# A change to a kernel

A Trainium2 kernel in Tile. Each change is traced through the code before it is run; then its result is given, and at the end why.

## The inputs

From the reference program:

~~~python
kernel_name = 'mk_macaron_d2_jaxref_r4_8c5c6d'
~~~

The reference program's inputs, by name, type and shape:

~~~text
L0_attn_x: float32 [8, 512, 256]
L0_attn_wq: float32 [256, 256]
L0_attn_wk: float32 [256, 256]
L0_attn_wv: float32 [256, 256]
L0_attn_in_proj_w: float32 [768, 256]
L0_attn_in_proj_b: float32 [768]
L0_attn_out_w: float32 [256, 256]
L0_attn_out_b: float32 [256]
L0_ffn_Wg: float32 [256, 8]
L0_ffn_W1: float32 [8, 256, 1024]
L0_ffn_b1: float32 [8, 1024]
L0_ffn_W2: float32 [8, 1024, 256]
L0_ffn_b2: float32 [8, 256]
L1_attn_w_q: float32 [16, 256, 64]
L1_attn_w_k: float32 [16, 256, 64]
L1_attn_w_v: float32 [16, 256, 64]
L1_attn_w_o: float32 [1024, 256]
L1_ffn_gate_w: float32 [16, 256]
L1_ffn_w1: float32 [16, 256, 128]
L1_ffn_w2: float32 [16, 128, 256]
L1_ffn_w3: float32 [16, 256, 128]
L1_ffn_ws1: float32 [256, 256]
L1_ffn_ws2: float32 [256, 256]
L1_ffn_ws3: float32 [256, 256]
~~~

## The kernel

This version passes the check below. Parts that the changes do not touch are left out, as marked.

~~~python
from contextlib import ExitStack
import numpy as np
import concourse.bass as bass
import concourse.tile as tile
from concourse import mybir
from concourse.masks import make_identity
F32 = mybir.dt.float32
BF16 = mybir.dt.bfloat16
I32 = mybir.dt.int32
AF = mybir.ActivationFunctionType
ALU = mybir.AluOpType
AX = mybir.AxisListType
# ... lines 13 to 16 left out
P = 128
B, S, D = 8, 512, 256
NT = B * S
TT = NT // P
DC = D // P
QT = S // P
# ... lines 23 to 28 left out
NEG = -1.0e30
H1, DK1 = 16, 64
# ... lines 31 to 34 left out
CH = 512
def bc(ap, axis, n):
    shape = list(ap.shape)
    shape.insert(axis, n)
    return ap.unsqueeze(axis).to_broadcast(shape)
class Kernel:
    def __init__(self, ctx, tc, w):
        self.tc, self.nc, self.w = tc, tc.nc, w
        nc = self.nc
        self.const = const = ctx.enter_context(tc.tile_pool(name="const", bufs=1))
# ... lines 45 to 52 left out
        self.ident = const.tile([P, P], F32, name="ident")
# ... lines 54 to 84 left out
        self.before = const.tile([P, P], F32, name="before")
# ... lines 86 to 90 left out
    def clear(self, zero, part, parts):
        a, b = SLOTS * part // parts, SLOTS * (part + 1) // parts
        for rows in (self.slots_d, self.ys_d):
            rows = rows.rearrange("(j p) d -> p j d", p=P)
            self.nc.sync.dma_start(out=rows[:, a:b, :], in_=bc(zero, 1, b - a))
    def ln_tiles(self, pool):
        return pool.tile([P, TT, 2], F32, name="mv"), pool.tile([P, TT], F32, name="rstd")
    def ln_stats(self, pool):
        stats = self.ln_tiles(pool)
# ... lines 100 to 102 left out
    def ln_range(self, pool, stats, t0, n):
        self.ln_moments(pool, stats, t0, n)
        self.ln_finish(pool, stats, t0, n)
    def ln_moments(self, pool, stats, t0, n):
        nc, mv = self.nc, stats[0]
        for t in range(t0, t0 + n):
            st = pool.tile([P, 6], F32, name="bn", bufs=4)
            nc.vector.bn_stats(st, self.x[:, t, :])
            nc.vector.bn_aggr(mv[:, t, :], st)
    def ln_finish(self, pool, stats, t0, n):
        nc = self.nc
        mv, rstd = stats
        ts = slice(t0, t0 + n)
        y = pool.tile([P, n], F32, name=f"y{n}", bufs=2)
        nc.vector.tensor_scalar(y, mv[:, ts, 1], EPS, None, ALU.add)
        nc.scalar.activation(y, y, AF.Sqrt)
        nc.vector.reciprocal(y, y)
        u = pool.tile([P, n], F32, name=f"u{n}", bufs=2)
        nc.vector.tensor_tensor(u, y, y, ALU.mult)
        nc.vector.scalar_tensor_tensor(u, mv[:, ts, 1], EPS, u, ALU.add, ALU.mult)
        nc.vector.tensor_scalar(u, u, -0.5, 1.5, ALU.mult, ALU.add)
        nc.vector.tensor_tensor(rstd[:, ts], u, y, ALU.mult)
    def ln_apply(self, stats, g, xn, xnT, psum, tag, bufs):
        nc = self.nc
        mv, rstd = stats
# ... lines 128 to 134 left out
            tp = psum.tile([P, CH], F32, name="tp", tag=tag, bufs=bufs)
# ... lines 136 to 138 left out
    def evict(self, out, in_, n):
        if n % 2:
            self.nc.scalar.copy(out, in_)
        else:
            self.nc.vector.tensor_copy(out, in_)
    def ffn0(self, n, beside):
        with ExitStack() as ctx:
            E = mybir.EngineType
            with self.tc.manual_schedule(engines={E.PE, E.DVE, E.Activation, E.Pool}):
                self._ffn0(ctx, n, beside)
    def _ffn0(self, ctx, n, beside):
        nc, tc, w = self.nc, self.tc, self.w
        pool = ctx.enter_context(tc.tile_pool(name=f"f0_{n}", bufs=1))
        work = ctx.enter_context(tc.tile_pool(name=f"f0w_{n}", bufs=2))
        psum = ctx.enter_context(tc.tile_pool(name=f"f0p_{n}", bufs=2, space=PSUM))
# ... lines 154 to 170 left out
        lg = psum.tile([P, TT, E0], F32, name="lg", tag="rt", bufs=1)
        stats = mv, rstd = self.ln_tiles(pool)
        xns, xnTs = {}, {}
        def rows(g):
            xn = xns[g] = work.tile([P, QT, D], F32, name="xn", bufs=3)
# ... lines 176 to 181 left out
        def columns(g):
            xnT = xnTs[g] = work.tile([P, DC, CH], F32, name="xnT", bufs=2)
            for c in range(DC):
                tp = psum.tile([P, CH], F32, name="tp", tag="tp")
# ... lines 186 to 226 left out
        sp = psum.tile([P, 2, P], F32, name="sp", tag="tp")
# ... lines 228 to 266 left out
        sums = pool.tile([P, 2], F32, name="sums")
# ... lines 268 to 273 left out
        more = psum.tile([P, 2], F32, name="more", tag="psI", bufs=1)
# ... lines 275 to 330 left out
        ex = {}
        def gather(e):
            for h in range(ST // QT):
                t = ex[e, h] = work.tile([P, QT, WD], F32, name="ex", bufs=3)
# ... lines 335 to 347 left out
                tp = psum.tile([P, CH], F32, name="tp", tag="tp")
# ... lines 349 to 405 left out
    def reload(self, groups):
        rows = self.acc_d.rearrange("(t p) d -> p t d", p=P)
# ... lines 408 to 410 left out
    def attn0_weights(self, pool):
# ... lines 412 to 416 left out
        first = [load(x, D) for x in ("wqT", "wkT", "wvT")]
# ... lines 418 to 428 left out
    def _attn0(self, ctx, weights):
        nc, tc, w = self.nc, self.tc, self.w
        pool = ctx.enter_context(tc.tile_pool(name="a0", bufs=1))
        work = ctx.enter_context(tc.tile_pool(name="a0w", bufs=2))
        psum = ctx.enter_context(tc.tile_pool(name="a0p", bufs=1, space=PSUM))
        NC = H0 // 4
        N = B * NC
        G = N * QT
        LEAD = 6
        first, cos, sin, second, bqk = weights
# ... lines 439 to 464 left out
        wide = []
# ... lines 466 to 471 left out
        stats = self.ln_tiles(pool)
# ... lines 473 to 485 left out
        def based(b):
            rows = self.x[:, b * QT : b * QT + QT, :]
            nc.gpsimd.tensor_tensor(rows, rows, bc(bo, 1, QT), ALU.add)
        def normal(b):
            def run():
                mv, rstd = stats
                st = seq[b] = {}
                xn = st["xn"] = work.tile([P, QT, D], F32, name="xn", bufs=1)
                st["xnT"] = work.tile([P, DC, CH], F32, name="xnT")
                for i in range(QT):
                    t = b * QT + i
                    nc.vector.tensor_scalar(
                        xn[:, i, :], self.x[:, t, :], mv[:, t, 0:1], rstd[:, t : t + 1],
                        ALU.subtract, ALU.mult,
                    )
                if b > 1:
                    based(b)
            return run
        def turned(b, c):
            def run():
                st = seq[b]
                tp = bank("tp")
                for i in range(QT):
                    nc.tensor.transpose(
                        tp[:, i * P : i * P + P], st["xn"][:, i, c * P : c * P + P], self.ident
                    )
                nc.scalar.copy(st["xnT"][:, c, :], tp)
            return run
        def rope(b, n, c):
            def run():
# ... lines 516 to 526 left out
                    both = work.tile([P, 2, CH], F32, name="ex", bufs=6)
# ... lines 528 to 540 left out
        def value(b, i):
            def run():
                st = seq[b]
                if i == 0:
                    st["v"] = work.tile([P, QT, H0, 32], F32, name="v")
                    nc.gpsimd.memset(st["v"][:, :, :, HD0:], 1.0)
                pp = bank("pv")[:, :D]
                for k in range(DC):
                    nc.tensor.matmul(
                        pp, lhsT=st["rope", 2][:, k, i * P : i * P + P], rhs=wvi[:, k, :],
                        start=(k == 0), stop=(k == DC - 1),
                    )
                nc.scalar.copy(st["v"][:, i, :, :HD0], pp.rearrange("p (h d) -> p h d", h=H0))
            return run
        def sides(b, m, a):
            def run():
# ... lines 557 to 567 left out
                for u in range(2):
                    n = NC * b + 2 * m + u
                    ch = chunk.setdefault(n, {})
# ... lines 571 to 577 left out
        def side(b, i):
            def run():
# ... lines 580 to 586 left out
        def out(b, i):
            def run():
                t = b * QT + i
                yp = psum.tile([P, D], F32, name="yp", tag="m", bufs=1)
                for c in range(DC):
                    nc.tensor.matmul(
                        yp, lhsT=seq[b]["oT", i][:, c, :], rhs=wo[:, c, :], start=(c == 0), stop=(c == DC - 1)
                    )
                nc.vector.tensor_tensor(self.x[:, t, :], self.x[:, t, :], yp, ALU.add)
            return run
        def top(t):
            n, i = divmod(t, QT)
            qt = (2, 3, 0, 1)[i]
            ch, q, k = chunk[n], chunk[n][0], chunk[n][1]
            wd = (qt + 1) * P
            sps = [psum.tile([P, 2, CH], F32, name="sp", tag="s", bufs=3) for _ in range(2)]
# ... lines 603 to 608 left out
            def reduce(h):
                junk = work.tile([P, CH], F32, name="junk", bufs=1)
                nc.vector.tensor_tensor_reduce(
                    out=junk[:, :wd], in0=sps[h // 2][:, h % 2, :wd], in1=mask[:, S - wd :],
                    scale=1.0, scalar=NEG, op0=ALU.add, op1=ALU.max,
                    accum_out=tops[n % 3][:, qt, h, HD0 : HD0 + 1],
                )
            return reduce
        def lower(n):
            if n >= N:
                return None
            def run():
# ... lines 621 to 628 left out
        def exps(n, kt):
            ch, q, k = chunk[n], chunk[n][2], chunk[n][1]
            wd = (QT - kt) * P
            sts = [psum.tile([P, 2, CH], F32, name="st", tag="s", bufs=3) for _ in range(2)]
            for h in range(4):
                r = slice(32 * h, 32 * h + HD0 + 1)
                nc.tensor.matmul(
                    sts[h // 2][:, h % 2, :wd], lhsT=k[r, kt * P : kt * P + P], rhs=q[r, kt * P :],
                    start=True, stop=True,
                )
            def finish(u):
                st = sts[u]
                nc.vector.tensor_tensor(st[:, :, :P], st[:, :, :P], bc(maskT, 1, 2), ALU.add)
                ex = ch["ex", kt, u] = work.tile([P, 2, CH], F32, name="ex", bufs=6)
                nc.scalar.activation(ex[:, :, :wd], st[:, :, :wd], AF.Exp)
            return finish
        def products(n, kt):
            b, c = divmod(n, NC)
            ch = chunk[n]
            wd = (QT - kt) * P
            if kt == 0:
                ch["z"] = psum.tile([P, CH], F32, name="z", tag="z", bufs=1)
            for h in range(4):
                nc.tensor.matmul(
                    ch["z"][32 * h : 32 * h + 32, kt * P :], lhsT=seq[b]["v"][:, kt, 4 * c + h, :],
                    rhs=ch["ex", kt, h // 2][:, h % 2, :wd], start=(kt == 0), stop=(kt == QT - 1),
                )
            if kt == QT - 1:
                zs = ch["zs"] = work.tile([P, CH], F32, name="zs")
                nc.scalar.copy(zs, ch["z"])
        def divide(n):
            if n < 0:
                return None
            def run():
                b, c = divmod(n, NC)
                if c == 0:
                    seq[b]["o"] = work.tile([P, QT, D], F32, name="o")
                tp = psum.tile([P, CH], F32, name="tpz", tag="m", bufs=1)
                for qt in range(QT):
                    nc.tensor.transpose(
                        tp[:, qt * P : qt * P + P], chunk[n]["zs"][:, qt * P : qt * P + P], self.ident
                    )
                tz = work.tile([P, QT, 4, 32], F32, name="tz", bufs=1)
                nc.scalar.copy(tz.rearrange("p q h d -> p (q h d)"), tp)
                rec = work.tile([P, QT, 4], F32, name="rec", bufs=3)
                nc.vector.reciprocal(rec, tz[:, :, :, HD0])
                nc.gpsimd.tensor_tensor(
                    seq[b]["o"][:, :, 4 * c * HD0 : 4 * (c + 1) * HD0].rearrange("p q (h d) -> p q h d", h=4),
                    tz[:, :, :, :HD0], bc(rec, 3, HD0), ALU.mult,
                )
            return run
        def first_half(b):
            u = [[None, None] for _ in range(8)]
            if b + 1 < B:
                u[0] = [rope(b + 1, 1, 0), rope(b + 1, 1, 1)]
                u[1][0], u[3][0] = sides(b + 1, 0, 0), sides(b + 1, 0, 1)
            u[1][1], u[5][1] = divide(NC * b - 1), divide(NC * b)
            u[3][1], u[7][1] = lower(NC * b + 1), lower(NC * b + 2)
# ... lines 687 to 693 left out
        def second_half(b):
            u = [[None, None] for _ in range(8)]
            if b + 1 < B:
                u[0] = [rope(b + 1, 2, 0), sides(b + 1, 1, 0)]
                u[1][0], u[2][1] = rope(b + 1, 2, 1), sides(b + 1, 1, 1)
                u[4][1] = value(b + 1, 0)
                u[6] = [value(b + 1, 1), value(b + 1, 2)]
                u[7][0] = value(b + 1, 3)
            if b + 2 < B:
                u[2][0], u[3][0] = turned(b + 2, 0), turned(b + 2, 1)
                u[4][0], u[5][0] = rope(b + 2, 0, 0), rope(b + 2, 0, 1)
            u[1][1], u[5][1] = divide(NC * b + 1), divide(NC * b + 2)
            u[3][1], u[7][1] = lower(NC * b + 3), lower(NC * b + 4)
            return u
        def do(*units):
            for unit in units:
                if unit is not None:
                    unit()
        E = mybir.EngineType
        with tc.manual_schedule(engines={E.PE, E.DVE, E.Activation}):
            self.ln_range(pool, stats, 0, QT)
            do(normal(0), turned(0, 0), turned(0, 1), rope(0, 0, 0), rope(0, 0, 1), rope(0, 1, 0), rope(0, 1, 1))
            self.ln_range(pool, stats, QT, QT)
            do(normal(1), turned(1, 0), turned(1, 1), rope(0, 2, 0), sides(0, 0, 0), rope(0, 2, 1), sides(0, 0, 1))
# ... lines 718 to 722 left out
            rest = [sides(0, 1, a) for a in range(2)] + [value(0, i) for i in range(QT)]
            for t in range(LEAD):
# ... lines 725 to 727 left out
                do(rest.pop(0))
                reduce(2)
                reduce(3)
                if t < QT:
                    self.ln_moments(pool, stats, 8 + 2 * t, 2)
            self.ln_finish(pool, stats, 8, 8)
            lower(0)()
            for g in range(G):
                n, kt = divmod(g, QT)
                b, half = divmod(g // 8, 2)
                if g % 8 == 0:
                    units = (first_half, second_half)[half](b)
                    if half == 1 and b + 2 < B:
                        normal(b + 2)()
                if g >= 16 and g % 8 == 0 and g < 16 + 8 * B:
                    self.clear(mask[:, 0:D], g // 8 - 2, B)
                if g < 8:
                    self.ln_moments(pool, stats, 16 + 2 * g, 2)
                elif g == 8:
                    self.ln_finish(pool, stats, 16, 16)
                one, two = units[g % 8]
                reduce = top(g + LEAD) if g + LEAD < G else (lambda h: None)
                reduce(0)
                reduce(1)
                do(one)
                finish = exps(n, kt)
                reduce(2)
                finish(0)
                reduce(3)
                finish(1)
                if g > 0:
                    products(*divmod(g - 1, QT))
                do(two)
            products(N - 1, QT - 1)
            do(divide(N - 1))
            for i in range(0, QT, 2):
                do(side(B - 1, i), side(B - 1, i + 1), out(B - 1, i), out(B - 1, i + 1))
    def attn1_weights(self):
        nc, w = self.nc, self.w
        t = self.wide.tile([P, 4, DC * H1 * DK1], F32, name="wide")
        got = []
        for i, name in enumerate(("w_v", "w_q", "w_k", "w_o")):
            v = t[:, i, :].rearrange("p (c o) -> p c o", c=DC if i < 3 else H1 * DK1 // P)
            nc.sync.dma_start(out=v, in_=w[name].rearrange("(c p) o -> p c o", p=P))
            got.append(v)
        return got
    def attn1(self, weights, beside, after):
        with ExitStack() as ctx:
            self._attn1(ctx, weights, beside, after)
    def _attn1(self, ctx, weights, beside, after):
        nc, tc, w = self.nc, self.tc, self.w
        pool = ctx.enter_context(tc.tile_pool(name="a1", bufs=1, reuse_waits="tile"))
        work = ctx.enter_context(tc.tile_pool(name="a1w", bufs=2, reuse_waits="tile"))
        psum = ctx.enter_context(tc.tile_pool(name="a1p", bufs=1, space=PSUM, reuse_waits="tile"))
        HK = H1 * DK1
        NC = HK // P
        N = B * NC
        wv, wq, wk, wo = weights
        stats = self.ln_tiles(pool)
# ... lines 787 to 808 stand in the diff
                            tp[:, i * P : i * P + P], st["xn"][:, i, c * P : c * P + P], self.ident
                        )
                    self.evict(st["xnT"][:, c, :], tp, c)
                return run
            def value(i, h):
                def run():
                    if i == 0:
                        st["v", h] = work.tile([P, QT, CH], F32, name="v", bufs=3)
                    pp = psum.tile([P, CH], F32, name="pv", tag="m", bufs=3)
                    for k in range(DC):
                        nc.tensor.matmul(
                            pp, lhsT=st["xnT"][:, k, i * P : i * P + P], rhs=wv[:, k, h * CH : h * CH + CH],
                            start=(k == 0), stop=(k == DC - 1),
# ... lines 822 to 830 stand in the diff
            def side(a):
                def run():
                    pp = psum.tile([P, CH], F32, name="pq", tag="m", bufs=3)
                    for k in range(DC):
                        nc.tensor.matmul(
                            pp, lhsT=(wq, wk)[a][:, k, c * P : c * P + P], rhs=seq[b]["xnT"][:, k, :],
                            start=(k == 0), stop=(k == DC - 1),
                        )
                    t = ch[a] = work.tile([P, CH], F32, name=f"qk{a}", bufs=3)
                    if a == 0:
                        nc.scalar.mul(t, pp, 1.0 / DK1**0.5)
                    else:
                        nc.vector.tensor_copy(t, pp)
                return run
            return [side(0), side(1)]
# ... lines 846 to 854 stand in the diff
                sps.append(sp)
                for j in range(2):
                    r = slice(DK1 * j, DK1 * j + DK1)
                    nc.tensor.matmul(
# ... lines 859 to 873 stand in the diff
                ch["eT"] = work.tile([P, 2, QT, CH], F32, name="eT", bufs=1)
            for j in range(2):
# ... lines 876 to 885 stand in the diff
                    for j in range(2):
                        h, at = divmod((2 * c + j) * DK1, CH)
                        nc.tensor.matmul(
# ... lines 889 to 911 stand in the diff
                    t = b * QT + i
                    yp = psum.tile([P, D], F32, name="yp", tag="m", bufs=3)
                    for c in range(NC):
                        nc.tensor.matmul(
                            yp, lhsT=seq[b]["z"][c][:, i * P : i * P + P], rhs=wo[:, c, :],
                            start=(c == 0), stop=(c == NC - 1),
                        )
                    nc.vector.tensor_tensor(self.x[:, t, :], self.x[:, t, :], yp, ALU.add)
# ... lines 920 to 981 stand in the diff
        nc = self.nc
        T = vals.shape[1]
        left = pool.tile([P, T, n], F32, name=f"left{n}")
        nc.vector.tensor_copy(left, vals)
        for r in range(k):
            m = pool.tile([P, T], F32, name="m", bufs=2)
            nc.vector.tensor_reduce(m, left, AX.X, ALU.max)
            yield
            rank = pool.tile([P, T, n], F32, name=f"rank{n}")
            nc.vector.tensor_tensor(rank, left, bc(m, 2, n), ALU.is_equal)
            nc.vector.tensor_tensor(rank, rank, bc(self.desc[:, 0:n], 1, T), ALU.mult)
            yield
            m = pool.tile([P, T], F32, name="m", bufs=2)
            nc.vector.tensor_reduce(m, rank, AX.X, ALU.max)
            nc.vector.tensor_tensor(hots[:, r], rank, bc(m, 2, n), ALU.is_equal)
            yield
            if r < k - 1:
                nc.vector.scalar_tensor_tensor(left, hots[:, r], -2.0, left, ALU.mult, ALU.add)
class Grouped:
    def __init__(self, k, n, parts):
        self.k, self.n, self.parts = k, n, parts
        last = len(parts) - 1
        self.base = [sum(parts[:h]) for h in range(last + 2)]
        order, self.ready = [], []
        for h in range(last):
            full = -(-(self.base[h + 1] * P * TOPK - (h + 1) * E1 * (P - 1)) // P)
            order += [(h, j) for j in range(len(order), full)]
        self.closed = [0] + [sum(h <= g for h, _ in order) for g in range(last)]
        have = len(order)
        for h in range(last + 1):
            for j in list(range(have, TOPK * self.base[h + 1])) + list(range(FULL - E1 * h, SLOTS)):
                if j < SLOTS and (last, j) not in order:
                    order.append((last, j))
            self.ready.append(len(order))
        self.groups = []
        for at, (h, j) in enumerate(order):
            g = self.groups[-1] if self.groups else None
            if g and g[0] == h and g[1] + g[2] == j and g[2] < 4 and at not in self.ready:
                g[2] += 1
            else:
                self.groups.append([h, j, 1])
# ... lines 1023 to 1029 left out
        self.ended = late.tile([P, 2, len(parts)], F32, name=f"ended{len(parts)}")
        self.stats = k.ln_tiles(late)
        self.sent, self.of_part = [], [[] for _ in parts]
        self.got, self.y = [], {}
        self.stored = []
    def rows(self, engine, out, t):
        mv, rstd = self.stats
        engine.tensor_scalar(
            out, self.k.x[:, t, :], mv[:, t, 0:1], rstd[:, t : t + 1], ALU.subtract, ALU.mult
        )
    def send(self, h, t, row):
        nc, tc = self.k.nc, self.k.tc
        at = self.base[h] + t
        for r in range(TOPK):
            inst = nc.gpsimd.indirect_dma_start(
                out=self.k.slots_d[:, :],
                out_offset=bass.IndirectOffsetOnAxis(ap=self.slot[:, r, at : at + 1], axis=0),
                in_=row, in_offset=None, bounds_check=SLOTS * P - 1, oob_is_err=True,
            ).ins
# ... lines 1049 to 1052 left out
            tc.declare_no_dep(inst, group=f"read{self.n}", reason="rows of other tiles")
            tc.add_to_no_dep_group(f"slots{self.n}", inst)
            self.sent.append(inst)
            self.of_part[h].append(inst)
    def routing(self, h, lg, pool, row_psum, then):
        k, nc = self.k, self.k.nc
        HT = self.parts[h]
# ... lines 1060 to 1062 left out
        nc.vector.tensor_reduce(m, lg, AX.X, ALU.max)
        nc.vector.tensor_tensor(score, lg, bc(m, 2, E1), ALU.subtract)
        nc.scalar.activation(score, score, AF.Exp)
        m = pool.tile([P, HT], F32, name="m", bufs=2)
        nc.vector.tensor_reduce(m, score, AX.X, ALU.add)
        nc.vector.reciprocal(m, m)
        yield
        nc.vector.tensor_tensor(score, score, bc(m, 2, E1), ALU.mult)
        grouped = score.rearrange("p t (g j) -> p (t g) j", g=N_GROUPS)
        best = pool.tile([P, HT, N_GROUPS], F32, name="best")
        nc.vector.tensor_reduce(best.rearrange("p t g -> p (t g)"), grouped, AX.X, ALU.max)
# ... lines 1074 to 1077 left out
        nc.vector.tensor_tensor(
            masked.rearrange("p t (g j) -> p (t g) j", g=N_GROUPS), grouped,
            bc(gh[:, 0].rearrange("p t g -> p (t g)"), 2, GS), ALU.mult,
# ... lines 1081 to 1096 left out
        pb = row_psum(E1 * HT)
        nc.tensor.matmul(pb, lhsT=k.ones, rhs=chosen.rearrange(flat), start=True, stop=True)
        at = pool.tile([P, E1, HT], F32, name=f"left{E1}")
# ... lines 1100 to 1102 left out
        nc.vector.tensor_tensor(at.rearrange(flat), at.rearrange(flat), pb, ALU.subtract)
        pa = row_psum(E1 * HT)
# ... lines 1105 to 1107 left out
        over_i, over, tiles = small("over_i", I32), small("over"), small("tiles")
        nc.vector.tensor_scalar(over_i, count, P - 1, None, ALU.bitwise_and)
        nc.vector.tensor_scalar(count, count, 7, None, ALU.arith_shift_right)
        nc.vector.tensor_copy(tiles, count)
# ... lines 1112 to 1114 left out
        first = 0.0 if h == 0 else self.ends[:, 0:1]
        nc.vector.tensor_tensor_scan(full, k.ones[:, 0:E1], tiles, first, ALU.mult, ALU.add)
        begin, limit, jump = small("begin"), small("limit"), small("jump")
        nc.vector.tensor_tensor(begin, full, tiles, ALU.subtract)
        nc.vector.tensor_scalar(begin, begin, float(P), None, ALU.mult)
        nc.vector.tensor_scalar(limit, tiles, float(P), None, ALU.mult)
# ... lines 1121 to 1129 left out
        if h > 0:
            limit, jump, more, other = small("limit2"), small("jump2"), small("more"), small("other")
# ... lines 1132 to 1162 left out
        last = h == len(self.parts) - 1
# ... lines 1164 to 1177 left out
        row = row_psum(P)
        nc.tensor.matmul(row[0:1, :], lhsT=number, rhs=k.ident, start=True, stop=True)
        tiles = slice(self.closed[h], P if last else self.closed[h + 1])
# ... lines 1181 to 1208 left out
        assert sum(n for _, n in self.stored) >= ready
# ... lines 1210 to 1217 left out
        for store, tiles in self.stored:
# ... lines 1219 to 1224 left out
    def add(self, t, r, behind=None):
# ... lines 1226 to 1229 left out
        if behind is not None:
            self.k.tc.add_manual_dep(inst, behind.name, ORDER, reason="its rows may be late")
    def collect(self, flying, then=None):
        def step(t, r):
            def run(behind=None):
# ... lines 1235 to 1242 left out
    def enter(self, ctx):
# ... lines 1244 to 1246 left out
        self.work = ctx.enter_context(tc.tile_pool(name=f"f1w_{n}", bufs=2, reuse_waits="tile"))
        self.route = ctx.enter_context(tc.tile_pool(name=f"f1r_{n}", bufs=1, reuse_waits="tile"))
        self.psum = ctx.enter_context(tc.tile_pool(name=f"f1p_{n}", bufs=1, space=PSUM, reuse_waits="tile"))
        self.xn = k.wide.tile([P, TT, D], F32, name="wide")
        self.xnT, self.acts, self.lg = {}, {}, {}
# ... lines 1252 to 1275 left out
    def normal(self, g):
        for t in range(g * QT, g * QT + QT):
            self.rows(self.k.nc.vector, self.xn[:, t, :], t)
    def columns(self, g):
        nc = self.k.nc
        self.xnT[g] = self.pool.tile([P, DC, CH], F32, name="xnT", bufs=5)
        for c in range(DC):
            tp = self.psum.tile([P, CH], F32, name="tp", tag="x", bufs=2)
# ... lines 1284 to 1288 left out
    def logits(self, g):
        lg = self.row_psum(QT * E1).rearrange("p (t e) -> p t e", e=E1)
# ... lines 1291 to 1297 left out
        if h not in self.lg:
            self.lg[h] = self.route.tile([P, self.parts[h], E1], F32, name="lg", bufs=2)
        at = g * QT - self.base[h]
        self.k.nc.vector.tensor_copy(self.lg[h][:, at : at + QT, :], lg)
    def prepare(self, h):
        k = self.k
        a, b = self.base[h], self.base[h + 1]
        for t in range(a, b, 2):
            k.ln_moments(self.route, self.stats, t, 2)
            yield
        k.ln_finish(self.route, self.stats, a, b - a)
        yield
        for g in range(a // QT, b // QT):
            for t in range(g * QT, g * QT + QT, 2):
                for i in range(t, t + 2):
                    self.rows(k.nc.vector, self.xn[:, i, :], i)
                yield
            self.columns(g)
            yield
            self.logits(g)
            yield
# ... lines 1319 to 1323 left out
    def row_psum(self, cols):
        t = self.psum.tile([P, CH], F32, name="pp", tag="lg", bufs=1)
        return t[:, :cols]
    def shared(self, g):
# ... lines 1328 to 1347 left out
        def outputs(i):
            box = []
# ... lines 1350 to 1362 left out
    def tile_steps(self):
        k, nc, tc = self.k, self.k.nc, self.k.tc
        psum, work = self.psum, self.work
        LOAD = 4
        where = [(g, i, a + i) for g, (h, a, n) in enumerate(self.groups) for i in range(n)]
        st = [{} for _ in where]
        xs, ys = {}, {}
        def load(g):
# ... lines 1371 to 1379 left out
            for other in sent:
                tc.add_manual_dep(inst, other.name, SYNC, reason="all rows of the part are there")
# ... lines 1382 to 1384 left out
        def turn(j):
            g, i, number = where[j]
            tp = psum.tile([P, DC, P], F32, name="tpx", tag="x", bufs=2)
            for c in range(DC):
                nc.tensor.transpose(tp[:, c, :], xs[g][:, i, c * P : c * P + P], k.ident)
            st[j]["xT"] = work.tile([P, DC, P], F32, name="xT", bufs=3)
            nc.scalar.copy(st[j]["xT"], tp)
# ... lines 1392 to 1410 left out
        def back(j):
            tp = psum.tile([P, P], F32, name="tpa", tag="a", bufs=1)
            nc.tensor.transpose(tp, st[j]["a"], k.ident)
            st[j]["aT"] = work.tile([P, P], F32, name="aT", bufs=3)
            k.evict(st[j]["aT"], tp, j)
        def give(j):
            g, i, number = where[j]
            h, a, n = self.groups[g]
# ... lines 1419 to 1426 left out
            if i == n - 1:
                inst = nc.sync.dma_start(
                    out=k.ys_d.rearrange("(j p) d -> p j d", p=P)[:, a : a + n, :], in_=ys["at"][:, :n, :]
                ).ins
                tc.declare_no_dep(inst, group=f"got{self.n}", reason="rows of other tiles")
                tc.add_to_no_dep_group(f"stored{self.n}", inst)
                self.stored.append((inst, n))
# ... lines 1434 to 1438 left out
def advance(steps, n):
    for _ in range(n):
        if next(steps, "end") == "end":
            return False
    return True
class Pump:
    def __init__(self):
        self.units, self.pending = [], None
    def feed(self, more):
        self.units += more
    def run(self, n):
        for _ in range(n):
            if self.units:
                pe, dve = self.units.pop(0)
# ... lines 1453 to 1458 left out
def ffn1_before(k, f):
    E = mybir.EngineType
    nc = k.nc
    with ExitStack() as ctx, k.tc.manual_schedule(engines={E.PE, E.DVE, E.Activation, E.Pool, E.SP}):
# ... lines 1463 to 1468 left out
        groups = [f.shared(g) for g in range(TT // QT)]
        load, step, total = f.tile_steps()
        at = 0
        def units(*which):
            for g in which:
                pump.feed(groups[g][0])
                if g > 0:
                    pump.feed(groups[g - 1][1])
        def beside(routing, preparing):
            more = advance(routing, 2)
            return advance(preparing, 1) or more
        one = f.prepare(0)
        while advance(one, 1):
            pass
        routing, preparing = f.route_and_send(0), f.prepare(1)
        units(0, 1)
        while beside(routing, preparing):
            pump.run(1)
        load(0)
        routing, preparing = f.route_and_send(1), f.prepare(2)
        units(2, 3)
        while beside(routing, preparing):
            pump.run(1)
        routing, preparing = f.route_and_send(2), f.prepare(3)
        for h in (2, 3):
            more = True
            while at < f.closed[h - 1]:
                step(at)
                at += 1
                more = beside(routing, preparing)
            units(h + 2)
            while more:
                more = beside(routing, preparing)
                pump.run(1)
            if h == 2:
                routing, preparing = f.route_and_send(3), iter(())
        while at < f.closed[3]:
            step(at)
            at += 1
        units(6, 7)
        pump.feed(groups[7][1])
        while pump.units or pump.pending:
            pump.run(1)
        coming = f.collect(2)
        begin, weights = f.ready[0] + 6, None
        for i in range(at, total):
            step(i)
            if i == begin:
                weights = k.attn1_weights()
            if i >= begin and len(coming) > (TT + 2 - f.base[2]) * TOPK:
                coming.pop(0)()
        return weights, coming
class Front:
    def __init__(self, k, f, ctx):
        self.k, self.f = k, f
        self.pool = ctx.enter_context(k.tc.tile_pool(name="front", bufs=1, reuse_waits="tile"))
        self.gw = self.pool.tile([P, DC, E1], F32, name="gw")
# ... lines 1526 to 1533 stand in the diff
        for i in range(t % QT, t % QT + n):
            self.f.rows(self.k.nc.gpsimd, self.xn[:, i, :], t - t % QT + i)
        return self.xn
    def units(self, g, row_psum):
        k, nc = self.k, self.k.nc
        xn = self.normal(g * QT, QT)
        xnT = self.pool.tile([P, DC, CH], F32, name="xnT")
        def column(c):
            def run():
                tp = row_psum(CH)
                for i in range(QT):
                    nc.tensor.transpose(tp[:, i * P : i * P + P], xn[:, i, c * P : c * P + P], k.ident)
                k.evict(xnT[:, c, :], tp, c)
            return run
        def logits():
            lg = row_psum(QT * E1).rearrange("p (t e) -> p t e", e=E1)
            for i in range(QT):
                for c in range(DC):
                    nc.tensor.matmul(
                        lg[:, i, :], lhsT=xnT[:, c, i * P : i * P + P], rhs=self.gw[:, c, :],
                        start=(c == 0), stop=(c == DC - 1),
                    )
            nc.vector.tensor_copy(self.lg[:, g * QT : g * QT + QT, :], lg)
        return [column(c) for c in range(DC)] + [logits]
    def send(self, t):
        self.f.send(0, t, self.normal(t, 1)[:, t % QT, :])
def ffn1_after(k, f, out):
    E = mybir.EngineType
    nc = k.nc
    rows_out = out.rearrange("(t p) d -> p t d", p=P)
    with ExitStack() as ctx, k.tc.manual_schedule(engines={E.PE, E.DVE, E.Activation, E.Pool, E.SP}):
        f.enter(ctx)
        a = f.parts[0]
        load, step, total = f.tile_steps()
        f.expert_weights()
        load(0)
        f.shared_weights()
        part = f.prepare(1)
        while advance(part, 1):
            pass
        part = f.route_and_send(1)
        left = {t: 2 for t in range(TT)}
        def done(t):
            left[t] -= 1
            if left[t] == 0:
                nc.sync.dma_start(out=rows_out[:, t, :], in_=k.x[:, t, :])
        coming = f.collect(4, done)
        begin = f.ready[0] + 6
        rest, more = list(range(a // QT)), True
        for i in range(total):
            step(i)
            more = more and advance(part, 2)
            if not more and rest and i % 4 == 0:
                f.normal(rest.pop(0))
            if i >= begin:
                for _ in range(1 + i % 2):
                    coming.pop(0)()
        pump = Pump()
        order = list(range(a // QT, TT // QT)) + list(range(a // QT))
        def hidden(g):
            def turned():
                if g not in f.xnT:
                    f.columns(g)
            hs, os_ = f.shared(g)
            (pe, dve), rest = hs[0], hs[1:]
            return [((lambda: (turned(), pe())), dve)] + rest, [
                (pe, (lambda dve=dve, t=g * QT + i: (dve(), done(t)))) for i, (pe, dve) in enumerate(os_)
            ]
        groups = [hidden(g) for g in order]
        pump.feed(groups[0][0])
        for one, two in zip(groups, groups[1:]):
            pump.feed(two[0] + one[1])
        pump.feed(groups[-1][1])
        at = 0
        while pump.units or pump.pending:
            pump.run(1)
            for _ in range(min((3, 3, 1, 1, 1, 1)[at % 6], len(coming))):
                coming.pop(0)()
            at += 1
        for late in coming:
            late()
def tile_kernel(tc, w, out):
    with ExitStack() as ctx:
        k = Kernel(ctx, tc, w)
        with ExitStack() as first:
            pool = first.enter_context(tc.tile_pool(name="a0f", bufs=1))
            got = []
            k.ffn0(0, lambda: got.append(k.attn0_weights(pool)))
# ... lines 1622 to 1625 left out
        k.wide = ctx.enter_context(tc.tile_pool(name="wide", bufs=1))
        one = Grouped(k, 0, (8, 8, 8, 8))
        weights, coming = ffn1_before(k, one)
        two = Grouped(k, 1, (20, 12))
        k.attn1(weights, coming, two)
# ... lines 1631 to 1636 left out
def layouts(i):
# ... lines 1638 to 1642 left out
    return {
# ... lines 1644 to 1661 left out
        "w_q": i["L1_attn_w_q"].transpose(1, 0, 2).reshape(D, H1 * DK1),
        "w_k": i["L1_attn_w_k"].transpose(1, 0, 2).reshape(D, H1 * DK1),
        "w_v": i["L1_attn_w_v"].transpose(1, 0, 2).reshape(D, H1 * DK1),
# ... lines 1665 to 1690 left out
~~~

## The check

Each version is built for the chip and then run in the instruction-level simulator with its race detector on. The run must end, and the outputs must be finite and agree with the reference within bounds. A version can fail by a data race, a semaphore race, a deadlock, NaN or inf, wrong values, a read of memory that it has not written, or a refusal by the build. The simulator fills memory that was never written with NaN and refuses most reads of bytes that still belong to an earlier tile. Tile gives a tile its slot at its first write; tiles of one tag take their slots in the order in which the code first writes them, while other ready work may be reordered; a deadlock over slots is found when the kernel is built.

## Change 1, to the kernel above

~~~diff
--- before.py
+++ after.py
@@ -787,22 +787,20 @@
         seq, chunk = {}, {}
         def prepare(b):
             st = seq[b] = {"z": []}
-            def norm(c):
+            def normal():
+                mv, rstd = stats
+                st["xn"] = work.tile([P, QT, D], F32, name="xn", bufs=1)
+                st["xnT"] = work.tile([P, DC, CH], F32, name="xnT")
+                for i in range(QT):
+                    t = b * QT + i
+                    nc.vector.tensor_scalar(
+                        st["xn"][:, i, :], self.x[:, t, :], mv[:, t, 0:1], rstd[:, t : t + 1],
+                        ALU.subtract, ALU.mult,
+                    )
+                rows = self.x[:, b * QT : b * QT + QT, :]
+                nc.gpsimd.tensor_tensor(rows, rows, st["xn"], ALU.add)
+            def turned(c):
                 def run():
-                    mv, rstd = stats
-                    if c == 0:
-                        if b in (0, 3, 5):
-                            self.ln_range(pool, stats, b * QT, {0: 3, 3: 2, 5: 3}[b] * QT)
-                        st["xn"] = work.tile([P, QT, D], F32, name="xn", bufs=1)
-                        st["xnT"] = work.tile([P, DC, CH], F32, name="xnT")
-                        for i in range(QT):
-                            t = b * QT + i
-                            nc.vector.tensor_scalar(
-                                st["xn"][:, i, :], self.x[:, t, :], mv[:, t, 0:1], rstd[:, t : t + 1],
-                                ALU.subtract, ALU.mult,
-                            )
-                        rows = self.x[:, b * QT : b * QT + QT, :]
-                        nc.gpsimd.tensor_tensor(rows, rows, st["xn"], ALU.add)
                     tp = psum.tile([P, CH], F32, name="tpn", tag="m", bufs=3)
                     for i in range(QT):
                         nc.tensor.transpose(
@@ -822,9 +820,8 @@
                         )
                     nc.vector.tensor_copy(st["v", h][:, i, :], pp)
                 return run
-            return [norm(c) for c in range(DC)] + [
-                value(i, h) for h in range(HK // CH) for i in range(QT)
-            ]
+            v = [value(i, h) for h in range(HK // CH) for i in range(QT)]
+            return [[normal], [turned(0), turned(1)], v[0:2], v[2:3], v[3:4], v[4:6], v[6:7], v[7:8]]
         def heads(n):
             b, c = divmod(n, NC)
             ch = chunk[n] = {}
@@ -846,9 +843,7 @@
         def scores(g):
             n, half = divmod(g, 2)
             ch, q, k = chunk[n], chunk[n][0], chunk[n][1]
-            if half == 0:
-                ch["sums"] = work.tile([P, QT, 2], F32, name="sums", bufs=3)
-            sps = []
+            sps, nmax, sums = [], [], []
             for i in range(2):
                 qt = 2 * half + i
                 sp = psum.tile([P, 2, CH], F32, name="sp", tag="s", bufs=2)
@@ -859,15 +854,25 @@
                         sp[:, j, :], lhsT=q[r, qt * P : qt * P + P], rhs=k[r, :], start=True, stop=True
                     )
             for i, sp in enumerate(sps):
-                qt = 2 * half + i
-                nmax = work.tile([P, 2], F32, name="nmax", bufs=4)
-                latest[0] = nc.vector.tensor_reduce(nmax, sp, AX.X, ALU.max, negate=True).ins
-                ex = ch["ex", qt] = work.tile([P, 2, CH], F32, name="ex", bufs=4)
+                m = work.tile([P, 2], F32, name="nmax", bufs=4)
+                nc.vector.tensor_reduce(m, sp, AX.X, ALU.max, negate=True)
+                nmax.append(m)
+                sums.append(work.tile([P, 2], F32, name="sums", bufs=4))
+                ch["ex", 2 * half + i] = work.tile([P, 2, CH], F32, name="ex", bufs=4)
+            def exps(i):
                 for j in range(2):
                     nc.scalar.activation(
-                        ex[:, j, :], sp[:, j, :], AF.Exp,
-                        bias=nmax[:, j : j + 1], accum_out=ch["sums"][:, qt, j : j + 1],
+                        ch["ex", 2 * half + i][:, j, :], sps[i][:, j, :], AF.Exp,
+                        bias=nmax[i][:, j : j + 1], accum_out=sums[i][:, j : j + 1],
                     )
+            def divide(i):
+                rec = work.tile([P, 2], F32, name="rec", bufs=2)
+                nc.vector.reciprocal(rec, sums[i])
+                for j in range(2):
+                    row = ch["ex", 2 * half + i][:, j, :]
+                    nc.vector.tensor_scalar(row, row, rec[:, j : j + 1], None, ALU.mult)
+            exps(0)
+            return exps, divide
         def turn(n, qt):
             ch = chunk[n]
             if qt == 0:
@@ -876,10 +881,11 @@
                 tp = psum.tile([P, QT, P], F32, name="tp", tag="m", bufs=3)
                 for k in range(QT):
                     nc.tensor.transpose(tp[:, k, :], ch["ex", qt][:, j, k * P : k * P + P], self.ident)
-                self.evict(ch["eT"][:, j, :, qt * P : qt * P + P], tp, j)
+                self.evict(ch["eT"][:, j, :, qt * P : qt * P + P], tp, qt)
         def products(n):
             b, c = divmod(n, NC)
             ch = chunk[n]
+            box = []
             def run():
                 zp = psum.tile([P, CH], F32, name="zp", tag="z", bufs=1)
                 for k in range(QT):
@@ -889,23 +895,12 @@
                             zp[DK1 * j : DK1 * j + DK1, :], lhsT=seq[b]["v", h][:, k, at : at + DK1],
                             rhs=ch["eT"][:, j, k, :], start=(k == 0), stop=(k == QT - 1),
                         )
-                rec = work.tile([P, QT, 2], F32, name="rec", bufs=3)
-                nc.vector.reciprocal(rec, ch["sums"])
-                wide = work.tile([P, QT, 2, DK1], F32, name="wide", bufs=1)
-                nc.gpsimd.tensor_copy(wide, bc(rec, 3, DK1))
-                ch["wide"], ch["zp"] = wide, zp
-            def scale():
-                rp = psum.tile([P, CH], F32, name="rp", tag="m", bufs=3)
-                for qt in range(QT):
-                    nc.tensor.transpose(
-                        rp[:, qt * P : qt * P + P], ch["wide"][:, qt].rearrange("p h d -> p (h d)"), self.ident
-                    )
-                rs = work.tile([P, CH], F32, name="rs", bufs=1)
-                nc.scalar.copy(rs, rp)
+                box.append(zp)
+            def out():
                 zn = work.tile([P, CH], F32, name="zn", bufs=9)
-                nc.vector.tensor_tensor(zn, ch["zp"], rs, ALU.mult)
+                nc.scalar.copy(zn, box[0])
                 seq[b]["z"].append(zn)
-            return [run, scale]
+            return [run, out]
         def project(b):
             def out(i):
                 def run():
@@ -920,62 +915,85 @@
                 return run
             return [out(i) for i in range(QT)]
         front = Front(self, after, ctx)
-        latest = [None]
         def row_psum(cols):
             t = psum.tile([P, CH], F32, name="row", tag="m", bufs=3)
             return t[:, :cols]
-        steps = after.routing(0, front.lg, front.pool, row_psum, lambda: None)
+        known = []
+        steps = after.routing(0, front.lg, front.pool, row_psum, lambda: known.append(True))
         groups = after.parts[0] // QT
-        def ahead(n):
-            i = n - (NC * groups + 2)
-            if i == 0:
-                front.stats()
-            elif 1 <= i <= groups:
-                return front.units(i - 1, row_psum)
-            elif groups < i:
-                advance(steps, 6)
-            return []
-        with tc.manual_schedule(engines={mybir.EngineType.PE, mybir.EngineType.Pool}):
-            for piece in prepare(0) + heads(0) + heads(1):
+        def moments(pool, stats, t):
+            return lambda: self.ln_moments(pool, stats, t, 2)
+        own = {}
+        for first, tiles, n in ((3 * QT, 2 * QT, 10), (5 * QT, 3 * QT, 26)):
+            for t in range(0, tiles, 2):
+                own[n] = moments(pool, stats, first + t)
+                n += 1
+            own[n] = lambda first=first, tiles=tiles: self.ln_finish(pool, stats, first, tiles)
+        begin = NC * groups + 2
+        for t in range(0, after.parts[0], 2):
+            own[33 + t // 2] = moments(front.pool, after.stats, t)
+        assert len(own) == 4 + 6 + 2 + after.parts[0] // 2 and max(own) == begin
+        last = own[begin]
+        own[begin] = lambda: (last(), self.ln_finish(front.pool, after.stats, 0, after.parts[0]))
+        E = mybir.EngineType
+        with tc.manual_schedule(engines={E.PE, E.DVE, E.Activation, E.Pool}):
+            self.ln_range(pool, stats, 0, 3 * QT)
+            for piece in sum(prepare(0), []) + heads(0) + heads(1):
                 piece()
-            scores(0)
-            fill, tail, behind = [], [], None
+            exps, divide = scores(0)
+            exps(1)
+            divide(0)
+            divide(1)
+            fill, tail = [], []
             coming = prepare(1)
             for n in range(N):
                 b, c = divmod(n, NC)
                 if c == 0:
-                    coming = prepare(b + 1) if b + 1 < B else []
+                    coming = prepare(b + 1) if b + 1 < B else [[]] * NC
                 if n + 2 < N:
                     fill += heads(n + 2)
-                if c not in (3, 4):
-                    fill += coming[:2]
-                    coming = coming[2:]
-                fill += ahead(n)
+                fill += coming[c]
+                if 1 <= n - begin <= groups:
+                    fill += front.units(n - begin - 1, row_psum)
+                def ahead():
+                    if n > begin + groups:
+                        advance(steps, 1)
                 for half in range(2):
                     g = 2 * n + half
                     if g + 1 < 2 * N:
-                        scores(g + 1)
+                        exps, divide = scores(g + 1)
                     if half == 0 and tail:
                         tail.pop(0)()
-                    if half == 0 and n > 0:
+                    if half == 1:
                         for _ in range(min(TOPK, len(beside))):
-                            beside.pop(0)(behind)
-                    t = 2 * n + half - 2 * N + after.parts[0]
+                            beside.pop(0)()
+                    t = g - 2 * N + after.parts[0]
                     if t >= 0:
+                        assert known
                         front.send(t)
-                    behind = latest[0]
                     turn(n, 2 * half)
+                    more = g + 1 < 2 * N
+                    if more:
+                        exps(1)
                     if half == 0 and tail:
                         tail.pop(0)()
+                    ahead()
                     if fill:
                         fill.pop(0)()
+                    if more:
+                        divide(0)
                     turn(n, 2 * half + 1)
-                    left = 2 - half
-                    for _ in range(-(-len(fill) // left)):
+                    ahead()
+                    for _ in range(len(fill) if half else max(0, len(fill) - 3) // 2):
                         fill.pop(0)()
+                    if more:
+                        divide(1)
+                    ahead()
+                if n in own:
+                    own[n]()
                 tail = products(n)
-                if c == 0 and b > 0:
-                    fill += project(b - 1)
+                if b > 0 and c < 2:
+                    fill += project(b - 1)[2 * c : 2 * c + 2]
             for piece in tail + project(B - 1):
                 piece()
     def topk(self, pool, vals, n, k, hots):
@@ -1526,8 +1544,6 @@
         k.nc.sync.dma_start(out=self.gw, in_=k.w["gate_wT"].rearrange("(c p) e -> p c e", p=P))
         self.lg = self.pool.tile([P, f.parts[0], E1], F32, name="chosen")
         self.xn = {}
-    def stats(self):
-        self.k.ln_range(self.pool, self.f.stats, 0, self.f.parts[0])
     def normal(self, t, n):
         if t % QT == 0:
             self.xn = self.pool.tile([P, QT, D], F32, name="xn")
~~~

### Trace

1. The diff, hunk by hunk.
- `prepare(b)`: `norm(c)` splits into `normal` and `turned(c)`; the `ln_range` call at b = 0, 3, 5 leaves it. Tags "xn" (1), "xnT" (2), PSUM "m" (3).
- The return becomes eight lists, one per chunk c.
- `scores`: per-tile "sums" [P,2] (bufs 4); `exps` and `divide` become closures; "rec" [P,2] (2).
- `turn`: evict parity goes by `qt`.
- `products`: the "wide", "rp" and "rs" tiles go; `out` copies `zp` to "zn" (9) on ScalarE.
- Main loop: DVE and Activation join the manual schedule; `own` carries the statistics; `ahead`, `project` and the `beside` calls move; `behind` is dropped.
- `Front.stats` is removed.

2. Constants. QT = 512/128 = 4, TT = 32, HK = 1024, NC = 8, N = 64. `two = Grouped(k, 1, (20, 12))` makes `after.parts[0]` 20, so groups = 5 and begin = 42.

3. Is the softmax still the same function? `divide(i)` takes `reciprocal(rec, sums[i])` and scales each row of "ex" by `rec[:, j : j + 1]`. Query rows lie on partitions here, so each row is scaled by its own sum, and the later scaling of z is redundant. The `accum_out` columns of "sums" are written by `exps(i)`, issued before `divide(i)`: for g = 0 before the loop, afterwards `exps(0)` inside `scores` and `exps(1)` after the first `turn`. Both scalar operands are [P,1] fp32, legal on VectorE and ScalarE.

4. "ex", "s", "nmax" and "sums" slots. Trip n = 0, half 0: `scores(1)` writes both "s" slots, whose readers `exps(0)` and `exps(1)` of g = 0 are already issued. "ex" holds two tiles of g and two of g+1, which is 4 of 4; those of g-1 were transposed by the previous half's `turn`. "nmax" and "sums" likewise hold two pairs. PSUM is 2x2 + 3 + 1 = 8 banks.

5. "eT" has one buffer. `turn(n, 0)` first writes eT(n); the readers of eT(n-1) are in `products(n-1)`'s `run`, popped by the first `tail.pop(0)()`, ahead of `turn`. That is in program order.

6. "v" has three buffers. v(b+1, h=0) starts at c = 2, beside the two of b. v(b+1, h=1) starts with `v[4:6]` at c = 5 and needs v(b, 0), last read by the products of chunk 8b+3, run in iteration 8b+4. This fits.

7. "zn" has nine buffers and ScalarE is now in order. zn(8b+1) is written in iteration 8b+2 by the second tail pop. The ninth tile before it is z[0] of sequence b-1, whose readers `out(2)` and `out(3)` enter `fill` at the end of iteration 8b+1 and run after that pop. Is this a cycle? At n = 10, `fill` is [out2, out3, side, side, v, v]: out2 pops first, then `turn(10, 1)` takes two "m" slots, then (5-3)//2 = 1 pops out3. The yp of out2 is drained by VectorE, so out3 finds a slot without ScalarE. No cycle there.

8. The last such trip is n = 58, where `coming[2]` is empty. `fill` has 4; out2 pops, then (3-3)//2 = 0, so out3 falls to half 1, after `scores(118)` and `turn(58, 2)`. The two tiles of `turn(58, 1)` stay in "m", since qt = 1 evicts on ScalarE, which is held. `turn(58, 2)` evicts on VectorE and can use the third slot twice if slots come from a free pool, then out3 runs. Strict rotation would block it. The builder's slots come from a free pool, so no cycle is shown, with a small reserve of doubt.

9. The statistics. The old code called `ln_range` within `norm(0)` of b = 0, 3, 5, right before the first read. Now `self.ln_range(pool, stats, 0, 3 * QT)` covers tiles 0..11 before the loop. `own` places the rest.
- First entry (12, 8, 10): moments at n = 10, 11, 12, 13; finish at n = 14 for tiles 12..19.
- Second entry (20, 12, 26): moments at n = 26, 27, 28, 29, 30, 31; finish at n = 32 for tiles 20..31.
- `own[33 + t // 2]` fills 33..42. The count is 5 + 7 + 10 = 22 = 4 + 6 + 2 + 10, and max is 42, so the assertion holds.

10. When is each finish needed? `normal` of sequence b+1 is `coming[0]`, added at c = 0.
- Sequence 3, tiles 12..15: b = 2, n = 16. The finish at n = 14 precedes it.
- Sequence 5, tiles 20..23: b = 4, n = 32. The finish is also at n = 32, so the order inside the trip decides.

11. Trip n = 32 by hand. `fill` was drained by `len(fill) if half` at n = 31, and c = 7 adds no projection. At n = 32: `fill += heads(34)` gives two sides, and `fill += coming[c]` appends `normal`, three in all. The front adds nothing, as n < 43. Half 0: one `fill.pop(0)()` runs side 0; then max(0, 2-3)//2 = 0. Half 1: one pop runs side 1; then `for _ in range(len(fill) ...)` runs `normal`. Only after both halves does `if n in own: own[n]()` call `ln_finish(pool, stats, 20, 12)`.

12. What does `normal` of sequence 5 read? `mv[:, t, 0:1]` for t = 20..23 was written by the moments at n = 26 and 27. `rstd[:, t : t + 1]` for t = 20..23 has one writer, `nc.vector.tensor_tensor(rstd[:, ts], u, y, ALU.mult)` in `ln_finish`. Earlier finishes wrote columns 0..11 and 12..19 only. Another `stats` pair cannot stand in: `after.stats` is a separate tile.

13. Could the scheduler move the finish ahead? Dependencies follow code order, so the later write of rstd[20:32] is a write after this read; VectorE is also in `manual_schedule`, keeping program order. The read comes first on every schedule.

14. Remaining places. `front.send` has `assert known` at g = 108, n = 54; by then `ahead` has made 6 x 6 = 36 steps from n = 48, and the whole `routing` count is left out. `run(behind=None)` permits the bare `beside` calls. `xn` of sequence b is free before `normal` of b+1. The front statistics finish at the end of n = 42, before `front.units` at n = 43.

15. Weighing. The "zn" wait should resolve, and the routing step count is unseen. The read of rstd columns 20..23 at n = 32, before their only write, is certain. Those bytes are unwritten or hold an earlier pool's data. NaN would follow from it if they are unwritten, but the read itself is met first. The forecast is a read of unwritten memory.

Verdict before the run: it reads memory that it has not written, or goes out of bounds (chance of passing: 4 in 100).

### Result

The version read memory that it had not written, or went out of bounds.

~~~text
RuntimeError: Attempt to read data for sbuf tensor rstd_18528 (id: 2984) accessed memory that's potentially conflicting with
  - w13_sb_12562 (line 1273, 
~~~

## Trying a fix

Steps 11 and 12 found it: `rstd_18528` is, likely, the tile whose columns 20..23 `normal` reads at n = 32. `w13_sb_12562`, line 1273, is the earlier owner of those bytes; the message is cut there. The finish must come by n = 31, so its entry starts at 25.

~~~diff
--- before.py
+++ after.py
@@ -925,5 +925,5 @@
             return lambda: self.ln_moments(pool, stats, t, 2)
         own = {}
-        for first, tiles, n in ((3 * QT, 2 * QT, 10), (5 * QT, 3 * QT, 26)):
+        for first, tiles, n in ((3 * QT, 2 * QT, 10), (5 * QT, 3 * QT, 25)):
             for t in range(0, tiles, 2):
                 own[n] = moments(pool, stats, first + t)
~~~

Moments now fall at n = 25 to 30 and the finish at n = 31, before `normal` of sequence 5 at n = 32. The keys stay clear of 10..14 and 33..42, so 22 entries and a maximum of 42 still satisfy the assertion. No tile or slot is added. Left open are faults the read hid: a race, or x rows of tiles 20..31 not yet collected, though trip 25 leaves ample room for the `beside` calls. Chance of passing: 85 in 100.

The patched version passed the check.

The run bears out the forecast: the patched version passed, so no second fault showed behind the read; it was not run on a chip. The patch cures the fault, since the finish now precedes its first reader in program order, and gives up no part of the change. The forecast's "ample room for the `beside` calls" leaned on the left-out lines of `collect`. The patch moves only the second entry of `own`, so its pass also bears out that `rstd_18528` is the tile which that entry writes.

## Why change 1 failed

The rule comes from the check's text: most reads of memory not written, or of bytes that still belong to an earlier tile, are refused. In the passing kernel `ln_range` stood directly before this read inside `norm(0)`, so the finish always came first. The code settles the chip too: sequence 5 would be normalised with leftover bytes, giving wrong values.

The trace in hindsight. The forecast of the failure was right, and by the right cause. Steps 11 and 12 decided it: the first ran trip 32 by hand, and the second supplied the single writer of the columns. Both hold on recount.

On step 15's alternative, the message names `w13_sb_12562` as potentially conflicting on those bytes, which points to an earlier tile's data; the rest of the message is cut. The patched version keeps the "zn" arrangement of steps 7 and 8 unchanged and passed, so that wait does resolve there; step 8 had leaned on slots coming from a free pool, which the printed code does not show. Step 14's routing step count rested on left-out lines; the patched version got past `assert known`.

To carry over. When a change moves the write of a value from directly before its use into a table keyed by loop trip, compute the trip of the entry that writes what a reader reads and compare it with the trip of that value's first reader. The write must come first in program order; if the trips are equal, check which stands first inside the loop body.
